# A change to a kernel

A Trainium2 kernel in raw Bass. Each change is traced through the code before it is run; then its result is given, and at the end why.

## The inputs

The reference program's inputs, by name, type and shape:

~~~text
L0_attn_x: float32 [8, 256, 128]
L0_attn_Wq: float32 [512, 128]
L0_attn_Wk: float32 [512, 128]
L0_attn_Wv: float32 [1024, 128]
L0_attn_Wg: float32 [1024, 128]
L0_attn_Wo: float32 [128, 1024]
L0_attn_gn_weight: float32 [1024]
L0_attn_gn_bias: float32 [1024]
L0_ffn_ln1_g: float32 [128]
L0_ffn_ln1_b: float32 [128]
L0_ffn_w_qkv: float32 [128, 384]
L0_ffn_b_qkv: float32 [384]
L0_ffn_w_o: float32 [128, 128]
L0_ffn_b_o: float32 [128]
L0_ffn_ln2_g: float32 [128]
L0_ffn_ln2_b: float32 [128]
L0_ffn_gate_w: float32 [128, 8]
L0_ffn_gate_b: float32 [8]
L0_ffn_W1: float32 [8, 128, 512]
L0_ffn_b1: float32 [8, 512]
L0_ffn_W2: float32 [8, 512, 128]
L0_ffn_b2: float32 [8, 128]
~~~

## The kernel

This version passes the check below. Parts that the changes do not touch are left out, as marked.

~~~python
from contextlib import ExitStack
import numpy as np
import concourse.bass as bass
from concourse import mybir
F32 = mybir.dt.float32
F32R = mybir.dt.float32r
U32 = mybir.dt.uint32
ALU = mybir.AluOpType
ACT = mybir.ActivationFunctionType
AX = mybir.AxisListType
P = 128
SEQ = 256
D = 128
# ... lines 14 to 20 left out
E, FT = 8, 4
HR, DR = 8, 64
# ... lines 23 to 89 left out
def build(nc, a, out):
# ... lines 91 to 96 left out
    with ctx:
# ... lines 98 to 131 left out
        sel = picked.enter_context(nc.sbuf_tensor("sel", [P, 2, 2, GA, P], F32R))
# ... lines 133 to 150 left out
        before = sb("before", [1, E, E])
# ... lines 152 to 189 left out
        ou = sb("ou", [P, 2, SEQ])
        bvb = ou[:, 0, 0:P]
        rec = sb("rec", [P, 2, 2, 4])
        o_tm = sb("o_tm", [P, CT, D])
        oT = sb("oT", [P, CH])
        x1 = sb("x1", [P, CT, D])
        st2 = sb("st2", [P, CT, 6])
        mv2 = sb("mv2", [P, CT, 2])
        r2 = sb("r2", [P, CT])
        h2n = oT
        lg = sb("lg", [P, CT, E])
        top = sb("top", [P, CT, 8])
        tix = sb("tix", [P, CT, 8], U32)
        tif = sb("tif", [P, CT, 2])
        dv = sb("dv", [P, CT])
        ev = sb("ev", [P, CT])
        den = sb("den", [P, 2, CT])
        ffn_only.close()
        scope[0] = ctx
        oh = sb("oh", [P, 2, 2, P])
        on = sb("on", [P, 2, SEQ])
        sg1 = sb("sg1", [P, HR, SEQ])
        zh = sb("zh", [P, SEQ], F32R)
        zl = sb("zl", [P, SEQ], F32R)
        th = sb("th", [P, 2, 2 * SEQ])
        qkr = [sb("qr", [P, 2, 4, SEQ]), sb("kr", [P, 2, 4, SEQ])]
        swap = sb("swap", [P, 2, 4, SEQ])
        sgT = [sb("sg0", [P, HR, SEQ]), sg1]
        ps = ctx.enter_context(nc.psum_tensor("ps", [P, 8, 512], F32))
        xs_d = nc.dram_tensor("xs", [XPAGES * P, DW], U32, kind="Internal").ap()
        os_d = nc.dram_tensor("os", [4 * NTOK + XPAGES * P, D], F32, kind="Internal").ap()
        ld = {k: ctx.enter_context(nc.semaphore("ld_" + k)) for k in ("x0", "x", "w", "late", "moe", "rwin", "r", "blank")}
        zeroed = sg("zeroed", 0)
        rw_high = sg("rw_high", 0)
        rw_low = sg("rw_low", 0)
        bob = sg("bob", 0)
        picks = sg("picks", 7)
        f = {k: sg("f_" + k, v) for k, v in dict(
            stat=8, rstd=1, xn=4, z=4, xnb=1, hTp=1, hT=1, qkp=2, hi=2, low=2, spread=8, strip_q=4, strip_k=4, vps=1, vaug=1,
            s_ps=16, smax=16, mTp=8, qm=8, st_ps=16, pexp=16, pv=8, ou=8, oqp=8, rec=8, o_tm=8, oTp=1, oT=1,
            x1p=1, x1=1, stat2=8, rstd2=1, z2=5, h2Tp=1, h2n=1, lgp=1, lg=1, top=4, tix=4, dv=2, ev=1, gw=4, one=2, taken=1, cum=4,
            half=1, x1c=4, x_done=4, chain=6, chain2=1).items()}
        m = {k: sg("m_" + k, v) for k, v in dict(
            start=4, rankp=1, pick=1, lim=1, slotf=1, sidx=1, table=16, eid=1, page=1,
            xTp=TILES, xT=TILES, ws=TILES, zps=TILES, hid=FT * TILES, outp=TILES, osb=TILES).items()}
        scattered = [sg("scattered%d" % i, 16 * 2 * CT) for i in range(2)]
        xl = [sg("xl%d" % i, 0) for i in range(8)]
        xo = [sg("xo%d" % i, 0) for i in range(8)]
        gathered = [sg("gat%d" % i, 16) for i in range(8)]
        r = {k: sg("r_" + k, v) for k, v in dict(
            stat=8, rstd=1, z=4, chain_z=1).items()}
        r.update({k: sg("r_" + k, v) for k, v in dict(
            zTp=1, zT=1, zh=1, zl=1, qkp=4, qk=4, swap_q=64, swap_k=64, swap_sin=4, cos=4, rot=4, vp=4, vr=4, gp=4, th=4, sgT=4, scp=8, sc=8, op=8, ost=16, omv=16,
            chain=8, ors=8, shift=8, oh=16, ohTp=8, on=8, yT=8, wop=1, x_done=1).items()})
        swapped = r["swap_q"], r["swap_k"]
        stored = ctx.enter_context(nc.semaphore("stored"))
        passed = ctx.enter_context(nc.semaphore("passed"))
        x_flat = x_sb[:].rearrange("p n d -> p (n d)")
        x_tok = x_d.rearrange("b (t p) d -> p (b t) d", p=P)
        out_tok = out.rearrange("b (t p) d -> p (b t) d", p=P)
        c_iota, c_page = route[:, 0:E], route[:, E:2 * E]
        c_thr = route[0:1, 2 * E:2 * E + E * TT].rearrange("p (e i) -> p e i", i=TT)
        c_below = route[0:1, 2 * E + E * TT:2 * E + E * TT + E * E].rearrange("p (e k) -> p e k", k=E)
        c_tile = route[0:1, 2 * E + E * TT + E * E:]
        NLD_W, NLD_LATE, NLD_MOE, NLD_R = 6, 5, 2, 5
        block = ctx.enter_context(nc.Block())
        def run_ffn(e, eng, rnd):
            n0 = rnd * NCH
            if rnd == 0:
                eng.pre(e, 0)
            eng.head(e, n0)
            for n in range(n0, n0 + NCH):
                eng.steps(e, n)
        def opens(n):
            return n % NCH == 0
        def closes(n):
            return n % NCH == NCH - 1
        def following(n, s):
            if s < 7:
                return n, s + 1
            return None if closes(n) else (n + 1, 0)
        def preceding(n, s):
# ... lines 272 to 277 stand in the diff
            start_ret(e, ret)
            run_ret(e, ret)
            run_ffn(e, ffn, 1)
            moe.experts(e, 1)
        def x_part(c, t):
            return x_flat[:, (c * CT + t) * D:(c * CT + t + 1) * D]
        def score_banks(u):
            return slice(0, 2) if u % 2 == 0 else slice(6, 8)
        HT, Q, K, V = 0, 2, 4, 7
        CHAIN = dict(merged=1, attended=3, rows2=4, halved=5, head2=5, logits=6, route=7)
        CLOSING = dict(merged=1, attended=2, rows2=3, halved=7, head2=4, logits=5, route=6)
        def chain(n):
            return CLOSING if closes(n) else CHAIN
        def ranked(n, s):
            return {(2, 6): n - 2, (3, 0): n - 2, (3, 7): n - 1}.get((n % NCH, s))
        RANKED_AT = 64
        def rank_bank(n):
            return ps[:, 5, RANKED_AT:RANKED_AT + (CT + 1) * E]
        AT = {piece: t for t, piece in enumerate(("out_t", "merged", "attended", "rows2", "head2", "logits", "route", "ranks", "table"))}
        SPREAD = {3: ((0, 0), (0, 1)), 4: ((0, 2), (0, 3)), 5: ((1, 0), (1, 1)), 6: ((1, 2), (1, 3))}
        FIRST_SPREAD = tuple((k, g) for g in range(GA) for k in range(2))
        FIRST_BANK = {HT: 0, Q: 6, K: 7, V: 1}
        def extra_bank(e_n, slot, first):
            return FIRST_BANK[slot] if first else 5
        def first_spread_bank(i):
            return (2, 3, 5)[i % 3]
        PROJ, OUT = 13, (13, 14)
        SIN, ADD = (15, 16, 17, 18), (19, 20, 21, 22)
        SILU = (23, 24, 25, 26)
        PLAN = (((0,), (1,)), ((2,), (3,)), ((4,), (5,)), ((SILU[0], 6), (SIN[0], SILU[1])),
                ((7, SIN[1]), (OUT[0], SIN[2])), ((8, SILU[2], SIN[3]), (OUT[1], ADD[0])),
                ((SILU[3], 9, ADD[1]), (10, ADD[2])), ((11, ADD[3]), (12,)))
        FIRST = (*range(7), SILU[0], 7, SILU[1], 8, SILU[2], 9, SILU[3], 10, 11, 12, *SIN, *ADD)
        LAG = 4
        def start_ret(e, eng):
            for p in FIRST:
                eng.piece(e, 0, 0, 0, p)
        def run_ret(e, eng):
            for c in range(NCH):
                eng.steps(e, c, range(2 * HR + (LAG if c == NCH - 1 else 0)), c > 0, c < NCH - 1)
            for p in OUT:
                eng.piece(e, 2 * NCH - 1, NCH - 1, 1, p)
        def planned(e, eng, c, u, gap, before, after):
            for p in PLAN[u % HR][gap] if u < 2 * HR else ():
                half = u // HR
                if p not in OUT and (half == 0 or after):
                    eng.piece(e, 2 * c + 1 + half, c + half, 1 - half, p)
                if p in OUT and (half == 1 or before):
                    eng.piece(e, 2 * c - 1 + half, c - 1 + half, 1 - half, p)
        def on_way(u, before):
            return u < 2 * HR and (u >= 0 or before)
        def wait_earlier(e, sig, n, k):
            if sig(n, k) > 0:
                e.wait_ge(sig.sem, sig(n, k))
        def stage_of(t):
            return max(i for i in range(len(PAGES)) if PAGE0[i] <= t)
        def scatter_done(e, n):
            e.wait_ge(scattered[n % 2].sem, scattered[n % 2](n // 2 + 1, 0))
        class SpMoe:
            @staticmethod
            def load(e, rnd, t):
                k, i = rnd * TILES + t, stage_of(t)
                if t == PAGE0[i]:
                    for c in range(KNOWN[i - 1] if i else 0, KNOWN[i]):
                        scatter_done(e, rnd * NCH + c)
                    e.wait_ge(m["page"].sem, rnd * len(PAGES) + i + 1)
                if k >= 8:
                    e.wait_ge(m["xTp"].sem, k - 7)
                    e.wait_ge(xo[k % 8].sem, 16 * (k // 8))
                page = e.value_load(pidx[0:1, t:t + 1], min_val=0, max_val=XPAGES - 1)
                e.dma_start(xt[:, k % 8, :].bitcast(U32), xs_d[bass.ds(page * P, P), :]).then_inc(xl[k % 8].sem, 16)
            @staticmethod
            def experts(e, rnd):
                for t in range(TILES):
                    SpMoe.load(e, rnd, t)
            @staticmethod
# ... lines 354 to 416 left out
        class PoolFfn:
# ... lines 418 to 467 left out
            def steps(e, n):
# ... lines 469 to 488 left out
                if closes(n):
# ... lines 490 to 590 left out
        class DveFfn:
# ... lines 592 to 602 left out
            @staticmethod
            def pre(e, n):
                DveFfn.stats(e, n)
                DveFfn.rows(e, n)
            @staticmethod
            def low_part(e, n, k, first=False):
                e.wait_ge(f["hi"].sem, f["hi"](n, k + 1))
                e.scalar_tensor_tensor(low[:, k, :], ps[:, extra_bank(n, (Q, K)[k], first), :], vec[:, BQK + k:BQK + k + 1], hi[:, k, :].bitcast(F32),
                                       ALU.add, ALU.subtract).then_inc(f["low"].sem, 1)
            @staticmethod
            def weigh(e, n, s):
                bb, g = divmod(s, GA)
                e.wait_ge(f["oqp"].sem, f["oqp"](n, s + 1))
                o = ps[:, 4, SEQ:2 * SEQ].rearrange("p (q j k) -> p q j k", q=2, k=32)
                e.reciprocal(rec[:, s % 2, :, :], o[:, :, :, DK]).then_inc(f["rec"].sem, 1)
                e.wait_ge(f["rec"].sem, f["rec"](n, s + 1))
                e.tensor_tensor(o_tm[:, 2 * bb:2 * bb + 2, 32 * g:32 * g + 32].rearrange("p q (j k) -> p q j k", k=DK), o[:, :, :, 0:DK],
                                rec[:, s % 2, :, :].unsqueeze(3).broadcast_to([P, 2, 4, DK]), ALU.mult).then_inc(f["o_tm"].sem, 1)
            @staticmethod
            def biggest(e, n, s, pr):
                e.wait_ge(f["s_ps"].sem, f["s_ps"](n, 2 * s + pr + 1))
                e.tensor_reduce(msp[:, s % 2, :, 64 * pr + AUG:64 * pr + AUG + 33:32].rearrange("p q j -> p j q"),
                                ps[:, score_banks(2 * s + pr), :].rearrange("p j (q k) -> p j q k", q=2), AX.X, ALU.max, negate=True).then_inc(f["smax"].sem, 1)
            @staticmethod
            def attended(e, n):
                x1c = x1[:].rearrange("p t d -> p (t d)")
                bank = 4 if closes(n) else 5
                e.wait_ge(f["x1p"].sem, f["x1p"](n, 1))
                e.wait_ge(f["xnb"].sem, f["xnb"](n, 1))
                e.tensor_tensor(x1c, ps[:, bank, :], xn[:, n % 2, :, :].rearrange("p t d -> p (t d)"), ALU.add).then_inc(f["x1"].sem, 1)
            @staticmethod
            def stats2(e, n):
                e.wait_ge(f["x1"].sem, f["x1"](n, 1))
                norm_stats(e, n, lambda t: x1[:, t, :], st2, mv2, f["stat2"])
            @staticmethod
            def rows2(e, n):
                e.wait_ge(f["stat2"].sem, f["stat2"](n, 8))
                e.wait_ge(f["rstd2"].sem, f["rstd2"](n, 1))
                if n >= 2:
                    scatter_done(e, n - 2)
                for t in range(CT):
                    e.tensor_scalar(rows[:, n % 2, :, t, 0:D], x1[:, t, :].unsqueeze(1).broadcast_to([P, 2, D]), mv2[:, t, 0:1], r2[:, t:t + 1],
                                    ALU.subtract, ALU.mult).then_inc(f["z2"].sem, 1)
                if n == 0:
                    e.wait_ge(ld["late"], 16 * NLD_LATE)
                c = n % NCH
                e.tensor_copy(rows[:, n % 2, :, :, D:D + 1].bitcast(U32), tok[:, n // NCH, :, CT * c:CT * c + CT].unsqueeze(3)).then_inc(f["z2"].sem, 1)
            @staticmethod
            def halved(e, n):
                xc = x_flat[:, n % NCH * CH:(n % NCH + 1) * CH]
                e.scalar_tensor_tensor(xc, x1[:].rearrange("p t d -> p (t d)"), 0.5, xc, ALU.mult, ALU.add).then_inc(f["half"].sem, 1)
            @staticmethod
            def head(e, n):
                if n == 0:
                    e.wait_ge(ld["w"], 16 * NLD_W)
                    e.wait_ge(zeroed.sem, 4)
                    e.tensor_copy(bvb[:], vec[:, BV:BV + 1].broadcast_to([P, P])).then_inc(bob.sem, 1)
                if n == 0:
                    e.wait_ge(ld["x"], 16)
                DveFfn.stats(e, n + 1)
                DveFfn.low_part(e, n, 0, True)
                DveFfn.low_part(e, n, 1, True)
                for i, (k, g) in enumerate(FIRST_SPREAD):
                    if k:
                        e.wait_ge(f["spread"].sem, f["spread"](n, i + 1))
                        e.tensor_scalar(kp[:, n % 2, g, :], ps[:, first_spread_bank(i), :], vec[:, BAUG + 1:BAUG + 2], None, ALU.add).then_inc(f["strip_k"].sem, 1)
                if n == 0:
                    e.wait_ge(bob.sem, 2)
                    e.tensor_tensor(bo_bc[:], bo_bc[:], ps[:, 4, 0:D], ALU.add).then_inc(bob.sem, 1)
                DveFfn.biggest(e, n, 0, 0)
                DveFfn.biggest(e, n, 0, 1)
                DveFfn.rows(e, n + 1)
            @staticmethod
            def steps(e, n):
                old = None if opens(n) else n - 1
                new = None if closes(n) else n + 1
# ... lines 679 to 687 stand in the diff
                    if s == at["attended"] and old is not None:
                        DveFfn.attended(e, old)
                    if s == Q and new is not None:
                        DveFfn.low_part(e, new, 0)
                    if s == K and new is not None:
                        DveFfn.low_part(e, new, 1)
                    if known is not None:
                        e.wait_ge(m["rankp"].sem, m["rankp"](known, 1))
                    if s == at["logits"] and old is not None:
                        DveFfn.logits(e, old)
                    if known is not None:
                        DveMoe.picked(e, known)
                        DveMoe.slots(e, known)
                    if s == 1 and n % NCH < NCH - 2:
                        DveFfn.stats(e, n + 2)
                    if s == 2 and n % NCH < NCH - 2:
                        DveFfn.rows(e, n + 2)
                    if s == at["attended"] and old is not None:
                        DveFfn.stats2(e, old)
                    if s == at["rows2"] and old is not None:
                        DveFfn.rows2(e, old)
                    if s == at["halved"] and old is not None:
                        DveFfn.halved(e, old)
                    if s == at["logits"] and old is not None:
                        DveFfn.choose(e, old)
                    if s == at["route"] and old is not None:
                        DveFfn.route(e, old)
                    if closes(n) and s == 1:
                        DveMoe.table(e, n // NCH, 0, 0)
                    if closes(n) and s == 4:
                        DveMoe.table(e, n // NCH, 0, 1)
                    if n == 0:
# ... lines 720 to 727 stand in the diff
                    DveFfn.weigh(e, n, 7)
                if t == AT["attended"]:
                    DveFfn.attended(e, n)
                    DveFfn.stats2(e, n)
                if t == AT["rows2"]:
                    DveFfn.rows2(e, n)
                if t == AT["merged"]:
                    DveMoe.table(e, n // NCH, 1, 0)
                if t == AT["head2"]:
                    DveMoe.table(e, n // NCH, 1, 1)
                if t == AT["logits"]:
                    DveFfn.logits(e, n)
                    DveFfn.choose(e, n)
                if t == AT["route"]:
                    DveFfn.route(e, n)
                if t == AT["ranks"]:
                    DveMoe.picked(e, n)
                    DveMoe.slots(e, n)
                if t == AT["table"]:
                    DveMoe.table(e, n // NCH, 2, 0)
                if t == AT["table"] + 1:
                    DveMoe.table(e, n // NCH, 2, 1)
                if t == AT["table"] + 2:
                    DveFfn.halved(e, n)
            @staticmethod
            def split_low(e, s):
                e.wait_ge(rw_high.sem, s + 1)
                e.tensor_tensor(rwl[:, 2 * s:2 * s + 2, :], rw_in[:, 2 * s:2 * s + 2, :], rwh[:, 2 * s:2 * s + 2, :].bitcast(F32), ALU.subtract).then_inc(rw_low.sem, 1)
            @staticmethod
            def logits(e, n):
                if n == 0:
                    e.wait_ge(ld["late"], 16 * NLD_LATE)
                e.wait_ge(f["lgp"].sem, f["lgp"](n, 1))
                e.tensor_tensor(lg[:], ps[:, 4 if closes(n) else 5, 0:CT * E].rearrange("p (t x) -> p t x", x=E), gb_bc[:].unsqueeze(1).broadcast_to([P, CT, E]), ALU.add).then_inc(f["lg"].sem, 1)
            @staticmethod
            def choose(e, n):
                e.wait_ge(f["lg"].sem, f["lg"](n, 1))
                e.sem_inc(passed)
                for t in range(CT):
                    e.max(top[:, t, :], lg[:, t, :]).then_inc(f["top"].sem, 1)
                e.wait_ge(f["top"].sem, f["top"](n, 4))
                e.tensor_tensor(dv[:], top[:, :, 1], top[:, :, 0], ALU.subtract).then_inc(f["dv"].sem, 1)
                for t in range(CT):
                    e.max_index(tix[:, t, :], top[:, t, :], lg[:, t, :]).then_inc(f["tix"].sem, 1)
                e.wait_ge(f["tix"].sem, f["tix"](n, 4))
                e.tensor_copy(tif[:], tix[:, :, 0:2]).then_inc(f["dv"].sem, 1)
            @staticmethod
            def route(e, n):
                c = n % NCH
                mine = slice(CT * c, CT * c + CT)
                if n == 0:
                    for dst in (cum[:, 0, :], over[:, :, TT], nxt[:]):
                        e.tensor_copy(dst, c_page[0:dst.shape[0], :]).then_inc(m["start"].sem, 1)
                    e.memset(shift[:], 0.0).then_inc(m["start"].sem, 1)
                    e.wait_ge(m["start"].sem, 4)
                e.wait_ge(f["dv"].sem, f["dv"](n, 2))
                for i in range(2):
                    e.tensor_tensor(oh8[:, i, :, :], c_iota.unsqueeze(1).broadcast_to([P, CT, E]), tif[:, :, i:i + 1].broadcast_to([P, CT, E]),
                                    ALU.is_equal).then_inc(f["one"].sem, 1)
                e.wait_ge(f["one"].sem, f["one"](n, 2))
                e.tensor_tensor(taken[:], oh8[:, 0, :, :], oh8[:, 1, :, :], ALU.add).then_inc(f["taken"].sem, 1)
                e.wait_ge(f["taken"].sem, f["taken"](n, 1))
                for t in range(CT):
                    if t or c:
                        e.wait_ge(f["cum"].sem, f["cum"](n, t))
                    e.tensor_tensor(cum[:, CT * c + t + 1, :], cum[:, CT * c + t, :], taken[:, t, :], ALU.add).then_inc(f["cum"].sem, 1)
        expert = {}
        class DveMoe:
            @staticmethod
            def picked(e, n):
                e.wait_ge(m["rankp"].sem, m["rankp"](n, 1))
                src = rank_bank(n)
                e.tensor_tensor(pick[:], oh8[:], src[:, 0:CT * E].rearrange("p (t x) -> p t x", x=E).unsqueeze(1).broadcast_to([P, 2, CT, E]),
                                ALU.mult).then_inc(m["pick"].sem, 1)
                e.tensor_copy(lim[:], src[0:1, CT * E:]).then_inc(m["lim"].sem, 1)
            @staticmethod
# ... lines 804 to 809 left out
            def table(e, rnd, i, part):
# ... lines 811 to 814 left out
                def known(k):
                    e.wait_ge(sig.sem, sig(G, k))
                if part == 0:
                    if G:
                        known(0)
# ... lines 820 to 822 left out
                    known(1)
                    e.tensor_reduce(last_page[:], over[:], AX.X, ALU.add).then_inc(sig.sem, 1)
                    known(2)
                    e.tensor_tensor(fresh[:], last_page[:], nxt[:], ALU.subtract).then_inc(sig.sem, 1)
                    known(3)
                    e.tensor_tensor(before[:], fresh[:].unsqueeze(1).broadcast_to([1, E, E]), c_below, ALU.mult).then_inc(sig.sem, 1)
                    known(4)
                    e.tensor_reduce(first[:], before[:], AX.X, ALU.add).then_inc(sig.sem, 1)
                    return
                known(5)
# ... lines 833 to 835 left out
                known(6)
                e.tensor_reduce(eidf[:, 0:NP], past[:, 0:NP, :], AX.X, ALU.add).then_inc(sig.sem, 1)
                known(7)
                e.tensor_tensor(step[:], shift[:, 1:], shift[:, 0:E], ALU.subtract).then_inc(sig.sem, 1)
                known(8)
                e.tensor_scalar(eidx[:, mine], eidf[:, 0:NP], 1.0, -1.0, ALU.mult, ALU.add).then_inc(m["eid"].sem, 1)
                known(9)
                e.tensor_tensor(moved[:, 0:NP, :], past[:, 0:NP, :], step[:].unsqueeze(1).broadcast_to([1, NP, E]), ALU.mult).then_inc(sig.sem, 1)
                known(10)
                e.tensor_reduce(pagef[:, 0:NP], moved[:, 0:NP, :], AX.X, ALU.add).then_inc(sig.sem, 1)
                known(11)
# ... lines 847 to 849 left out
                else:
                    e.tensor_scalar(used[:], first[:], -1.0, float(NP), ALU.mult, ALU.add).then_inc(sig.sem, 1)
                    known(12)
                    e.tensor_scalar(used[:], used[:], 0.0, None, ALU.max).then_inc(sig.sem, 1)
                    known(13)
                    e.tensor_tensor(used[:], used[:], fresh[:], ALU.min).then_inc(sig.sem, 1)
                    known(14)
# ... lines 857 to 888 left out
            def experts(e, rnd):
                n = rnd * NCH + NCH - 1
                for t in range(TILES + 1):
# ... lines 892 to 895 left out
                    DveFfn.last_chunk(e, n, t)
# ... lines 897 to 906 left out
        class DveRet:
# ... lines 908 to 948 left out
            def steps(e, c, steps, before, after):
# ... lines 950 to 967 left out
                for u in steps:
# ... lines 969 to 982 left out
                    if u == 2 and not after:
                        e.wait_ge(r["x_done"].sem, CB)
                        DveFfn.stats(e, NCH)
                    if u == 5 and not after:
                        DveFfn.rows(e, NCH)
        @block.vector
        def _(e):
            e.wait_ge(ld["x0"], 16)
            run(e, DveFfn, DveMoe, DveRet)
        class ActFfn:
# ... lines 993 to 1014 left out
            def evac_out(e, n, s):
                e.wait_ge(f["pv"].sem, f["pv"](n, s + 1))
                wait_earlier(e, f["oqp"], n, s - 1)
                e.activation(ou[:, s % 2, :], ps[:, 4, 0:SEQ], ACT.Identity).then_inc(f["ou"].sem, 1)
# ... lines 1019 to 1047 left out
            def steps(e, n):
                old = None if opens(n) else n - 1
                new = None if closes(n) else n + 1
# ... lines 1051 to 1055 left out
                for s in range(8):
                    behind = preceding(n, s)
# ... lines 1058 to 1074 left out
                    if behind:
                        ActFfn.evac_out(e, *behind)
# ... lines 1077 to 1159 left out
                    if on_way(u - 3, before):
                        affine(u - 3)
                    planned(e, ActRet, c, u, 1, before, after)
        @block.scalar
        def _(e):
            e.wait_ge(zeroed.sem, 1)
            e.activation(ev[:], mhalf[:], ACT.Exp)
            run(e, ActFfn, ActMoe, ActRet)
        def transposes(e, dst, src, sig):
            for t in range(CT):
                last = e.transpose(dst(t), src(t), ident[:])
            last.then_inc(sig.sem, 1)
        class PeFfn:
            @staticmethod
            def pre(e, n):
                pass
            @staticmethod
            def head_t(e, n, first=False):
                e.wait_ge(f["z"].sem, f["z"](n, 4))
                transposes(e, lambda t: ps[:, extra_bank(n, HT, first), t * P:(t + 1) * P], lambda t: z[:, t, :], f["hTp"])
            @staticmethod
            def query_key(e, n, k, first=False):
                e.matmul(ps[:, extra_bank(n, (Q, K)[k], first), :], wqk[:, k, :], hT[:], start=True, stop=True).then_inc(f["qkp"].sem, 1)
            @staticmethod
            def value_rows(e, n, first=False):
                for t in range(CT):
                    last = e.matmul(ps[:, extra_bank(n, V, first), t * D:(t + 1) * D], hT[:, t * P:(t + 1) * P], wv[:], start=True, stop=True)
                last.then_inc(f["vps"].sem, 1)
            @staticmethod
            def spread(e, n, k, g, bank):
                for part, src in enumerate((hi, low)):
                    last = e.matmul(ps[:, bank, :], sel[:, k, part, g, :], src[:, k, :], start=(part == 0), stop=(part == 1))
                last.then_inc(f["spread"].sem, 1)
            @staticmethod
            def maxima_t(e, n, s):
                e.wait_ge(f["smax"].sem, f["smax"](n, 2 * s + 2))
                for q in range(2):
                    last = e.transpose(ps[:, 5, q * P:(q + 1) * P], msp[:, s % 2, q, :], ident[:])
                last.then_inc(f["mTp"].sem, 1)
            @staticmethod
            def scores(e, n, s):
                bb, g = divmod(s, GA)
                lo = bb * SEQ
                if opens(n) and s == 0:
                    e.wait_ge(f["vaug"].sem, f["vaug"](n, 1))
                    e.wait_ge(f["strip_q"].sem, f["strip_q"](n, GA))
                    e.wait_ge(f["strip_k"].sem, f["strip_k"](n, GA))
                wait_earlier(e, f["smax"], n, 2 * s)
                for q in range(2):
                    for u in range(2):
                        for jj in range(2):
                            j = 32 * (2 * u + jj)
                            last = e.matmul(ps[:, 6 * u + jj, q * SEQ:(q + 1) * SEQ], qp[j:j + 32, n % 2, g, lo + q * P:lo + (q + 1) * P],
                                            kp[j:j + 32, n % 2, g, lo:lo + SEQ], start=True, stop=True)
                        if q:
                            last.then_inc(f["s_ps"].sem, 1)
            @staticmethod
            def scores_t(e, n, s, pr):
                bb, g = divmod(s, GA)
                lo = bb * SEQ
                u = 2 * s + pr
                wait_earlier(e, f["pexp"], n, u)
                if pr == 0:
                    e.wait_ge(f["qm"].sem, f["qm"](n, s + 1))
                for q in range(2):
                    for jj in range(2):
                        j = 32 * (2 * pr + jj)
                        last = e.matmul(ps[:, 2 + jj, q * SEQ:(q + 1) * SEQ], kp[j:j + 32, n % 2, g, lo + q * P:lo + (q + 1) * P],
                                        qm[j:j + 32, s % 2, :], start=True, stop=True)
                last.then_inc(f["st_ps"].sem, 1)
            @staticmethod
            def values(e, n, s):
                bb, g = divmod(s, GA)
                e.wait_ge(f["pexp"].sem, f["pexp"](n, 2 * s + 2))
                if n == 0 and s == 0:
                    e.wait_ge(bob.sem, 3)
# ... lines 1236 to 1241 stand in the diff
                        at = ((2 * bb + k) * HA + 4 * g + j) * VW
                        last = e.matmul(ps[32 * j:32 * j + 32, 4, 0:SEQ], vaug[:, n % 2, at:at + 32], pt[:, (2 * s + j // 2) % 4, j % 2, k * SEQ:(k + 1) * SEQ],
                                        start=(k == 0), stop=(k == 1), tile_position=(0, 32 * j))
                last.then_inc(f["pv"].sem, 1)
# ... lines 1246 to 1251 stand in the diff
            @staticmethod
            def merged(e, n):
                e.wait_ge(f["o_tm"].sem, f["o_tm"](n, 8))
                transposes(e, lambda t: ps[:, 5, t * P:(t + 1) * P], lambda t: o_tm[:, t, :], f["oTp"])
            @staticmethod
            def attended(e, n, bank):
                e.wait_ge(f["oT"].sem, f["oT"](n, 1))
                for t in range(CT):
                    last = e.matmul(ps[:, bank, t * D:(t + 1) * D], oT[:, t * P:(t + 1) * P], wo[:], start=True, stop=True)
                last.then_inc(f["x1p"].sem, 1)
            @staticmethod
            def head2_t(e, n):
                e.wait_ge(f["z2"].sem, f["z2"](n, 5))
                transposes(e, lambda t: ps[:, 5, t * P:(t + 1) * P], lambda t: rows[:, n % 2, 0, t, 0:D], f["h2Tp"])
            @staticmethod
            def logits(e, n, bank):
                if n == 0:
                    e.wait_ge(ld["late"], 16 * NLD_LATE)
                e.wait_ge(f["h2n"].sem, f["h2n"](n, 1))
                for t in range(CT):
                    last = e.matmul(ps[:, bank, t * E:(t + 1) * E], h2n[:, t * P:(t + 1) * P], gate_w[:], start=True, stop=True)
                last.then_inc(f["lgp"].sem, 1)
            @staticmethod
            def head(e, n):
                if n == 0:
                    e.wait_ge(ld["w"], 16 * NLD_W)
                PeFfn.head_t(e, n, True)
                if n == 0:
                    e.wait_ge(bob.sem, 1)
                    e.wait_ge(zeroed.sem, 4)
                    e.matmul(ps[:, 4, 0:D], bvb[:], wo[:], start=True, stop=True).then_inc(bob.sem, 1)
                e.wait_ge(f["hT"].sem, f["hT"](n, 1))
                PeFfn.query_key(e, n, 0, True)
                PeFfn.query_key(e, n, 1, True)
                PeFfn.value_rows(e, n, True)
                e.wait_ge(picks.sem, picks(n // NCH, 7))
                e.wait_ge(f["low"].sem, f["low"](n, 2))
                for i, (k, g) in enumerate(FIRST_SPREAD):
                    if i >= 3:
                        before_k, before_g = FIRST_SPREAD[i - 3]
                        evacuated = (f["strip_q"], f["strip_k"])[before_k]
                        e.wait_ge(evacuated.sem, evacuated(n, before_g + 1))
                    PeFfn.spread(e, n, k, g, first_spread_bank(i))
                PeFfn.scores(e, n, 0)
            @staticmethod
            def extra(e, n, s):
                old = None if opens(n) else n - 1
                new = None if closes(n) else n + 1
                at, known = chain(n), ranked(n, s)
                if s == HT and new is not None:
                    PeFfn.head_t(e, new)
                if s == Q and new is not None:
                    e.wait_ge(f["hT"].sem, f["hT"](new, 1))
                    PeFfn.query_key(e, new, 0)
                if s == K and new is not None:
                    PeFfn.query_key(e, new, 1)
                if s == V and new is not None:
                    PeFfn.value_rows(e, new)
                if s == at["merged"] and old is not None:
                    PeFfn.merged(e, old)
                if s == at["attended"] and old is not None:
                    PeFfn.attended(e, old, 5)
                if s == at["head2"] and old is not None:
                    PeFfn.head2_t(e, old)
                if s == at["logits"] and old is not None:
                    PeFfn.logits(e, old, 5)
                if known is not None:
                    PeMoe.ranks(e, known)
            @staticmethod
            def extra_done(e, n, s):
                old = None if opens(n) else n - 1
                new = None if closes(n) else n + 1
                at, known = chain(n), ranked(n, s)
                if s == HT and new is not None:
                    e.wait_ge(f["hT"].sem, f["hT"](new, 1))
                if s == Q and new is not None:
                    e.wait_ge(f["low"].sem, f["low"](new, 1))
                if s == K and new is not None:
                    e.wait_ge(f["low"].sem, f["low"](new, 2))
                if s == V and new is not None:
                    e.wait_ge(f["vaug"].sem, f["vaug"](new, 1))
                if s == at["merged"] and old is not None:
                    e.wait_ge(f["oT"].sem, f["oT"](old, 1))
                if s == at["attended"] and old is not None:
                    e.wait_ge(f["x1"].sem, f["x1"](old, 1))
                if s == at["head2"] and old is not None:
                    e.wait_ge(f["h2n"].sem, f["h2n"](old, 1))
                if s == at["logits"] and old is not None:
                    e.wait_ge(f["lg"].sem, f["lg"](old, 1))
                if known is not None:
                    e.wait_ge(m["pick"].sem, m["pick"](known, 1))
                    e.wait_ge(m["lim"].sem, m["lim"](known, 1))
            @staticmethod
            def steps(e, n):
                new = None if closes(n) else n + 1
# ... lines 1347 to 1352 stand in the diff
                        e.wait_ge(evacuated.sem, evacuated(new, g + 1))
                    if ahead:
                        PeFfn.scores(e, *ahead)
                    PeFfn.scores_t(e, n, s, 0)
                    PeFfn.extra(e, n, s)
                    if behind:
                        PeFfn.values(e, *behind)
                    PeFfn.scores_t(e, n, s, 1)
                    if new is not None and s in SPREAD:
                        e.wait_ge(f["smax"].sem, f["smax"](ahead[0], 2 * ahead[1] + 1))
# ... lines 1363 to 1370 stand in the diff
                if t == AT["out_t"]:
                    PeFfn.out_t(e, n, 7)
                if t == AT["merged"]:
                    PeFfn.merged(e, n)
                if t == AT["attended"]:
                    PeFfn.attended(e, n, 4)
                if t == AT["head2"]:
                    PeFfn.head2_t(e, n)
                if t == AT["logits"]:
                    PeFfn.logits(e, n, 4)
                if t == AT["ranks"]:
                    PeMoe.ranks(e, n)
        class PeMoe:
            @staticmethod
            def ranks(e, n):
                dst, c = rank_bank(n), n % NCH
                e.wait_ge(f["cum"].sem, f["cum"](n, 4))
                e.matmul(dst, sums[:, 1, :], cum[:, CT * c:CT * c + CT + 1, :].rearrange("p t x -> p (t x)"), start=True, stop=False)
                e.matmul(dst[:, 0:CT * E], sums[:, 0, :], taken[:].rearrange("p t x -> p (t x)"), start=False, stop=True).then_inc(m["rankp"].sem, 1)
            @staticmethod
            def turned(e, rnd, t):
                k = rnd * TILES + t
                e.wait_ge(xl[k % 8].sem, 16 * (k // 8 + 1))
                if t >= 2:
                    e.wait_ge(m["xT"].sem, k - 1)
                e.transpose(ps[:, 6 + t % 2, 0:P], xt[:, k % 8, 0:D], ident[:]).then_inc(m["xTp"].sem, 1)
            @staticmethod
            def hidden(e, rnd, t):
                k = rnd * TILES + t
                e.wait_ge(m["xT"].sem, k + 1)
                e.wait_ge(m["ws"].sem, k + 1)
                for i in range(FT):
                    last = e.matmul(ps[:, t % 2, i * P:(i + 1) * P], ws[:, k % 4, i * P:(i + 1) * P], hTe[:, t % 2, :], start=True, stop=True)
                last.then_inc(m["zps"].sem, 1)
            @staticmethod
            def out(e, rnd, t):
                k, s = rnd * TILES + t, stage_of(t)
                if t == 0:
                    e.wait_ge(ld["moe"], 16 * NLD_MOE * (rnd + 1))
                if t == PAGE0[s]:
                    e.wait_ge(m["eid"].sem, rnd * len(PAGES) + s + 1)
                x = e.value_load(eidx[0:1, t:t + 1], min_val=0, max_val=E - 1)
                e.wait_ge(m["hid"].sem, FT * (k + 1))
                if t >= 2:
                    e.wait_ge(m["osb"].sem, k - 1)
                for i in range(FT):
                    last = e.matmul(ps[:, 2 + t % 2, 0:D], hid[:, t % 2, i, :],
                                    wpack[:, bass.ds(x, 1), WW2 + i * D:WW2 + (i + 1) * D].rearrange("p o w -> p (o w)"), start=(i == 0), stop=(i == FT - 1))
                last.then_inc(m["outp"].sem, 1)
            @staticmethod
            def experts(e, rnd):
                n = rnd * NCH + NCH - 1
                PeMoe.turned(e, rnd, 0)
                for t in range(TILES + 1):
                    if t + 1 < TILES:
                        PeMoe.turned(e, rnd, t + 1)
                    if t < TILES:
                        PeMoe.hidden(e, rnd, t)
                    if t == 0:
                        PeFfn.values(e, n, 7)
                    if t:
                        PeMoe.out(e, rnd, t - 1)
                    PeFfn.last_chunk(e, n, t)
        class PeRet:
            @staticmethod
            def released(e, s, p):
                if p <= 4:
                    e.wait_ge(r["qk"].sem, r["qk"](s, p))
                elif p <= 8:
                    e.wait_ge(r["sgT"].sem, r["sgT"](s, p - 4))
                else:
                    e.wait_ge(r["vr"].sem, r["vr"](s, p - 8))
            @staticmethod
            def piece(e, s, c, bb, p):
                if p in OUT:
# ... lines 1446 to 1448 left out
                    for h in range(HR):
                        last = e.matmul(ps[:, 5, t * D:(t + 1) * D], yT[:, bb, h, t * P:(t + 1) * P], rwo[:, h, :], start=(h == 0), stop=(h == HR - 1))
                    if t == 1:
                        last.then_inc(r["wop"].sem, 1)
# ... lines 1453 to 1460 left out
                if p == 0:
# ... lines 1462 to 1465 left out
                    for t in range(2):
                        last = e.transpose(ps[:, 5, t * P:(t + 1) * P], z[:, 2 * bb + t, :], ident[:])
                    last.then_inc(r["zTp"].sem, 1)
                elif p <= 4:
                    if p == 1:
                        e.wait_ge(r["zT"].sem, r["zT"](s, 1))
                    for k in range(2):
                        last = e.matmul(bank[:, k * SEQ:(k + 1) * SEQ], rw[:, 2 * (p - 1) + k, :], zT[:], start=True, stop=True)
                    last.then_inc(r["qkp"].sem, 1)
                elif p <= 8:
# ... lines 1476 to 1479 left out
                    for k in range(2):
                        for i, (w, x) in enumerate(((rwh, zh), (rwl, zh), (rwh, zl))):
                            last = e.matmul(bank[:, k * SEQ:(k + 1) * SEQ], w[:, 8 + 2 * (p - 5) + k, :], x[:], start=(i == 0), stop=(i == 2))
                    last.then_inc(r["gp"].sem, 1)
                else:
                    t, half = divmod(p - 9, 2)
                    for i, (w, x) in enumerate(((rwh, zh), (rwl, zh), (rwh, zl))):
                        last = e.matmul(bank, x[:, t * P:(t + 1) * P], w[:, 4 * half:4 * half + 4, :].rearrange("p k o -> p (k o)"),
                                        start=(i == 0), stop=(i == 2))
                    last.then_inc(r["vp"].sem, 1)
            @staticmethod
            def steps(e, c, steps, before, after):
                def scores(u):
# ... lines 1493 to 1496 left out
                    for lo, hi_, at in ((0, SEQ, 0), (P, SEQ, SEQ)):
                        for k in range(2):
                            j = DR * k
                            last = e.matmul(ps[:, k, at:at + hi_ - lo], qkr[1][j:j + DR, bb, hp, lo:lo + P], qkr[0][j:j + DR, bb, hp, lo:hi_], start=True, stop=True)
                            if at:
                                last.then_inc(r["scp"].sem, 1)
# ... lines 1503 to 1514 left out
                def normed_t(u):
                    e.wait_ge(r["oh"].sem, r["oh"](2 * c, 2 * u + 2))
                    wait_earlier(e, r["on"], 2 * c, u)
                    for q in range(2):
                        last = e.transpose(ps[:, 4, q * P:(q + 1) * P], oh[:, u % 2, q, :], ident[:])
                    last.then_inc(r["ohTp"].sem, 1)
# ... lines 1521 to 1530 left out
        def _(e):
            run(e, PeFfn, PeMoe, PeRet)
# ... lines 1533 to 1545 left out
~~~

## The check

Each version is built for the chip and then run in the instruction-level simulator with its race detector on. The run must end, and the outputs must be finite and agree with the reference within bounds. A version can fail by a data race, a semaphore race, a deadlock, NaN or inf, wrong values, a read of memory that it has not written, or a refusal by the build. The simulator fills memory that was never written with NaN and refuses most reads of bytes that still belong to an earlier tile.

## Change 1, to the kernel above

~~~diff
--- before.py
+++ after.py
@@ -272,6 +272,11 @@
             if s:
                 return n, s - 1
             return None if opens(n) else (n - 1, 7)
+        def two_back(n, s):
+            last = preceding(n, s) if s != 1 else None
+            return preceding(*last) if last else None
+        def settled(n, s):
+            return preceding(n, s) if s == 0 or (closes(n) and s == 7) else None
         def run(e, ffn, moe, ret):
             run_ffn(e, ffn, 0)
             moe.experts(e, 0)
@@ -679,9 +684,11 @@
                 at = chain(n)
                 for s in range(8):
                     bb, g = divmod(s, GA)
-                    ahead, behind, known = following(n, s), preceding(n, s), ranked(n, s)
+                    ahead, known = following(n, s), ranked(n, s)
                     e.wait_ge(f["mTp"].sem, f["mTp"](n, s + 1))
                     e.tensor_tensor(qm[:, s % 2, :], ps[:, 5, 0:SEQ], qp[:, n % 2, g, bb * SEQ:(bb + 1) * SEQ].bitcast(F32), ALU.add).then_inc(f["qm"].sem, 1)
+                    if two_back(n, s):
+                        DveFfn.weigh(e, *two_back(n, s))
                     if ahead:
                         DveFfn.biggest(e, *ahead, 0)
                         DveFfn.biggest(e, *ahead, 1)
@@ -720,8 +727,8 @@
                         DveFfn.split_low(e, s)
                     if closes(n) and s >= 5:
                         DveMoe.stage(e, n // NCH, s - 5)
-                    if behind:
-                        DveFfn.weigh(e, *behind)
+                    if settled(n, s):
+                        DveFfn.weigh(e, *settled(n, s))
             @staticmethod
             def last_chunk(e, n, t):
                 if t == AT["out_t"]:
@@ -1236,6 +1243,7 @@
                     e.wait_ge(zeroed.sem, 4)
                 if opens(n) and n and s == 0:
                     e.wait_ge(r["on"].sem, r["on"](2 * NCH, 0))
+                wait_earlier(e, f["ou"], n, s)
                 wait_earlier(e, f["o_tm"], n, s)
                 for k in range(2):
                     for j in range(4):
@@ -1246,6 +1254,7 @@
             @staticmethod
             def out_t(e, n, s):
                 e.wait_ge(f["ou"].sem, f["ou"](n, s + 1))
+                wait_earlier(e, f["o_tm"], n, s)
                 for q in range(2):
                     last = e.transpose(ps[:, 4, SEQ + q * P:SEQ + (q + 1) * P], ou[:, s % 2, q * P:(q + 1) * P], ident[:])
                 last.then_inc(f["oqp"].sem, 1)
@@ -1347,6 +1356,8 @@
                 for s in range(8):
                     ahead, behind = following(n, s), preceding(n, s)
                     PeFfn.maxima_t(e, n, s)
+                    if two_back(n, s):
+                        PeFfn.out_t(e, *two_back(n, s))
                     if new is not None and s - 1 in SPREAD:
                         k, g = SPREAD[s - 1][1]
                         evacuated = (f["strip_q"], f["strip_k"])[k]
@@ -1363,8 +1374,8 @@
                         for i, (k, g) in enumerate(SPREAD[s]):
                             e.wait_ge(f["low"].sem, f["low"](new, k + 1))
                             PeFfn.spread(e, new, k, g, i)
-                    if behind:
-                        PeFfn.out_t(e, *behind)
+                    if settled(n, s):
+                        PeFfn.out_t(e, *settled(n, s))
                     PeFfn.extra_done(e, n, s)
             @staticmethod
             def last_chunk(e, n, t):
~~~

### Trace

1. The diff, in order.
   - Hunk 1 adds `two_back(n, s)` and `settled(n, s)`, index helpers only.
   - Hunk 2 (DVE `steps`) drops `behind` and adds `weigh(*two_back)` after the `qm` add. It touches PSUM bank 4 upper half, `rec`, `o_tm`, and semaphores `oqp`, `rec`, `o_tm`.
   - Hunk 3 replaces the `weigh(*behind)` that ended each step with `weigh(*settled)`.
   - Hunk 4 (PE `values`) adds `wait_earlier(e, f["ou"], n, s)`; bank 4 lower half.
   - Hunk 5 (PE `out_t`) adds `wait_earlier(e, f["o_tm"], n, s)`; bank 4 upper half, `ou`.
   - Hunk 6 (PE `steps`) adds `out_t(*two_back)` after `maxima_t`.
   - Hunk 7 replaces the final `out_t(*behind)` with `out_t(*settled)`.

2. Is every pair visited once and in order? For n=0: s=0 gives `preceding` None, so neither helper fires. At s=1, `two_back` is None by its test and `settled` is None. At s=2 it is (0,0), at s=3 (0,1), and at s=7 (0,5). For n=1, s=0, `two_back` is (0,6) and `settled` is (0,7); s=1 gives none; s=2 gives (1,0). For closing n=3, s=7 gives (3,5) and then `settled` (3,6), and `last_chunk` at t=0 does (3,7). At n=4, which opens, nothing fires before s=2. That is eight per chunk, ascending, matching `oqp=8`, `rec=8`, `o_tm=8`. PE and DVE use the same helpers, so counts agree.

3. Does a removed name remain in use? The DVE loop printed between hunks 2 and 3 uses `ahead`, `known`, `old`, `new`, `at`, never `behind`. PE still unpacks `behind` for `values`.

4. Bank 4, `values` against its readers. `values(n,s)` writes `ps[..., 4, 0:SEQ]`. The previous reader is `evac_out(n,s-1)` on ACT. Formerly `out_t(s-1)` stood between them on PE and waited for `ou`. Now at step 3, PE issues `out_t(n,1)` and then `values(n,2)`; `out_t(n,1)` waits `ou` 8n+2, and the added wait in `values(n,2)` also asks `ou` 8n+2. At step 1, `values(n,0)` asks `ou` 8n, meaning (n-1,7) is evacuated. The lower half is safe at each index.

5. Could `weigh` on DVE read bank 4 while PE writes it? `weigh(n,1)` at step 3 waits `oqp` 8n+2 and ends with `o_tm` 8n+2. `values(n,2)` waits `o_tm` 8n+2 before its first matmul. `out_t(n,2)` at step 4 waits `o_tm` 8n+2 too. At s=0 of chunk n, PE does `out_t(n-1,6)`, `values(n-1,7)` with `o_tm` at 8(n-1)+7, then `out_t(n-1,7)` with the same count; `weigh(n-1,6)` supplies it. Closing step 7 has `out_t(3,5)`, `values(3,6)` waiting `o_tm` 30, and `out_t(3,6)` waiting `o_tm` 30 and `ou` 31. In the experts phase `values(3,7)` waits 31 of both, supplied by `settled` on DVE and ACT's step-7 evacuation. No pair is open.

6. Could ACT's read of bank 4 collide with PE or DVE? The Trainium skill's PSUM page says any two engines on one bank and quadrant collide, even at different columns. `evac_out(n,2)` waits `pv` 8n+3. That matmul followed `out_t(n,1)` in PE's queue, and the page states that matmuls complete in program order; it also followed `weigh(n,1)` through `o_tm`. The next bank 4 write is `out_t(n,2)`, which waits `ou` 8n+3. The chain values, evac, out_t, weigh, values stays strictly serial.

7. The double buffers. `evac_out(n,s)` writes `ou[:, s % 2]`, last read by `out_t(s-2)`; its wait `oqp(n, s-1)` counts that transpose. `rec[:, s % 2]` is rewritten by `weigh(s)` after `oqp(s+1)`, whose transpose waited for `o_tm(n,s)`, so the read in `weigh(s-2)` is complete.

8. `o_tm` against `merged`. `merged(n-1)` runs in `extra` at s=1 and waits `o_tm(n-1,8)`. `weigh(n-1,7)` runs at the end of DVE's step 0, so that is available. The first overwrite, `weigh(n,0)` at step 2, waits for `out_t(n,0)`, which PE issues after those transposes. Had s=0 lacked the second visit, `merged` would have stalled; `settled` covers it.

9. Does the looser end of step expose other DVE writes? Formerly `weigh(behind)` tied DVE to the late part of PE's step s. `qm[:, s % 2]` is rewritten at s+2 after `mTp(n, s+3)`, a PE transpose later than both `scores_t(n,s)`. `msp[:, (s+1) % 2]` is rewritten after `s_ps` of scores issued behind `maxima_t(s)`, hence behind the read at s-1. `rows(n+2)` at s=2 replaces `z`, read by `head_t(n+1)` at s=0; `mTp` for step 2 is behind that. `low_part(new, 0)` at s=2 replaces `low[:, 0, :]`, last read by spreads in steps 3 and 4 of the prior chunk or in `head`, again behind `mTp`. `taken` is rewritten by `route` only after `picked` waited `rankp` where both meet, as at (2,6) before (2,7). These close through explicit counts.

10. Bank 5 at the step edges: `extra_done` keeps all its waits, and `maxima_t` still precedes the moved `out_t`, which uses only bank 4. Scores use banks 0, 1, 6, 7 with `smax` waits unchanged.

11. Is there a cycle? At step s, PE's `maxima_t` needs `smax` from DVE step s-1. `out_t(s-2)` needs `ou` from ACT step s-1, whose `oqp` wait is for `out_t(s-4)` at the latest, and `o_tm` from DVE step s-1. DVE's `weigh(s-2)` then needs only that transpose; `qm` before it needs `maxima_t(s)`. PE's `values(s-1)` needs `weigh(s-2)`, placed before `biggest(ahead)`, which itself awaits scores issued before `values`. For ACT at chunk start, `evac_out(n,0)` wants `oqp` 8n-1, given by `out_t(n-1,6)` at step 0. ACT lines 1058 to 1074 are left out, but PE formerly demanded the same `ou` count at the end of step s-1, so the demand only came later. No loop forms.

12. Round change. `values(4,0)` keeps `r["on"]`, and asks `ou` and `o_tm` at 32, both reached in the experts phase after n=3. `bvb` shares `ou[:, 0]`; `evac_out(0,0)` follows `pv`, behind `bob` 3. Negative or zero counts at n=0 are skipped by `wait_earlier`. No numeric operand, shape or start flag changes, and `o_tm` and `ou` each keep one incrementing engine.

13. Forecast: no fault stands. The riskiest new access is the early `out_t(*two_back)` write into bank 4 beside the deferred `weigh`, closed by `wait_earlier(e, f["o_tm"], n, s)` in `out_t` and its twin in `values`. Remaining doubt lies in unprinted ACT and Pool lines that might have leaned on the old step end.

Verdict before the run: it passes the check (chance of passing: 90 in 100).

### Result

The version passed the check. It also gave the right result on a Trainium2 chip.

## Why change 1 passed

A near version failed with a data race:

~~~text
PsumBankConflict: PSUM bank conflict (core 0): PE WRITE(ps) and the earlier DVE READ(ps) both use PSUM bank 4, partitions 0-31, and nothing orders them: the earlier instruction is DVE instruction #54 and engine PE is only synchronized with DVE instructions through #51.
Prior Instruction I-3334 : DVE Reciprocal wait:S[f_oqp]>=1 out=[dt.float32@rec_set:[[16, 128], [1, 8]]] in=[dt.float32@ps_set+2312:[[4096, 128], [32, 8]]]  update:S[f_rec]++1
[cut]
~~~

From that version to this one:

~~~diff
--- before.py
+++ after.py
@@ -688,9 +688,9 @@
                     e.wait_ge(f["mTp"].sem, f["mTp"](n, s + 1))
                     e.tensor_tensor(qm[:, s % 2, :], ps[:, 5, 0:SEQ], qp[:, n % 2, g, bb * SEQ:(bb + 1) * SEQ].bitcast(F32), ALU.add).then_inc(f["qm"].sem, 1)
+                    if two_back(n, s):
+                        DveFfn.weigh(e, *two_back(n, s))
                     if ahead:
                         DveFfn.biggest(e, *ahead, 0)
                         DveFfn.biggest(e, *ahead, 1)
-                    if two_back(n, s):
-                        DveFfn.weigh(e, *two_back(n, s))
                     if s == at["attended"] and old is not None:
                         DveFfn.attended(e, old)
@@ -1245,4 +1245,5 @@
                     e.wait_ge(r["on"].sem, r["on"](2 * NCH, 0))
                 wait_earlier(e, f["ou"], n, s)
+                wait_earlier(e, f["o_tm"], n, s)
                 for k in range(2):
                     for j in range(4):
@@ -1356,4 +1357,6 @@
                     ahead, behind = following(n, s), preceding(n, s)
                     PeFfn.maxima_t(e, n, s)
+                    if two_back(n, s):
+                        PeFfn.out_t(e, *two_back(n, s))
                     if new is not None and s - 1 in SPREAD:
                         k, g = SPREAD[s - 1][1]
@@ -1362,6 +1365,4 @@
                     if ahead:
                         PeFfn.scores(e, *ahead)
-                    if two_back(n, s):
-                        PeFfn.out_t(e, *two_back(n, s))
                     PeFfn.scores_t(e, n, s, 0)
                     PeFfn.extra(e, n, s)
~~~

Bank 4 is shared by halves. `values` writes `ps[32 * j:32 * j + 32, 4, 0:SEQ]`, while `weigh` reads the upper half. Separate columns do not help: the Trainium skill's PSUM page says two engines on one bank and one 32-partition quadrant at once collide, and the checker's message applies the same rule.

The delay makes this easy to break. At step 2, PE issues `out_t(0,0)` and then `values(0,1)`, just as DVE runs `weigh(0,0)`. The old order had `weigh(0,0)` at the end of step 1.

The near version lacked `wait_earlier(e, f["o_tm"], n, s)` in `values`. It failed on a DVE `Reciprocal` waiting for `f_oqp` >= 1, which is the first `weigh`, reading at `ps_set+2312`, in bank 4's upper half. The PE write covers partitions 0-31, so it is likely the j = 0 matmul of `values(0,1)`; the message does not name it. The `ou` wait proves only that ACT has evacuated.

With the line, `values(0,1)` waits for `o_tm` 1, incremented by the multiply of `weigh(0,0)`, which itself waits for the reciprocal. In the middle, `values(n,2)` waits for 8n+2. PE in turn orders the next evacuation through `pv`.

The trace in hindsight. The forecast was right. Step 5 decided it: it names `weigh` against `values` and closes the pair with the `o_tm` count, the very wait whose absence failed in the near version. Step 6 adds the bank rule that makes separate halves insufficient. Step 11 rested partly on left-out ACT lines, and step 13 kept that doubt together with the Pool lines. The simulator pass settles it for the checked run, and the chip run gave the right result.

To carry over. When a PSUM read is delayed past the next matmul into the same bank and quadrant, check that the matmul waits for a count that proves the read complete, even if the two use different columns; a wait on another engine's evacuation does not cover it unless that engine had itself waited for the reader.
